# A change to a kernel

A Trainium2 kernel in raw Bass. Each change is traced through the code before it is run; then its result is given, and at the end why.

## The inputs

From the reference program:

~~~python
kernel_name = 'mk_gps_d1_gnn_r8_78e2d6'
~~~

The reference program's inputs, by name, type and shape:

~~~text
x: float32 [2500, 256]
src: int32 [42500]
dst: int32 [42500]
L0_gnn_W0: float32 [512, 256]
L0_gnn_b0: float32 [256]
L0_gnn_W1: float32 [512, 256]
L0_gnn_b1: float32 [256]
L0_gnn_W2: float32 [512, 256]
L0_gnn_b2: float32 [256]
L0_gnn_Wf: float32 [1024, 256]
L0_gnn_bf: float32 [256]
L0_mix_w_qkv: float32 [256, 768]
L0_mix_b_qkv: float32 [768]
L0_mix_kln_g: float32 [32]
L0_mix_kln_b: float32 [32]
L0_mix_vln_g: float32 [32]
L0_mix_vln_b: float32 [32]
L0_mix_w1: float32 [256, 256]
L0_mix_b1: float32 [256]
L0_mix_w2: float32 [256, 256]
L0_mix_b2: float32 [256]
L0_ffn_Wr: float32 [256, 8]
L0_ffn_br: float32 [8]
L0_ffn_ln_g: float32 [8, 256]
L0_ffn_ln_b: float32 [8, 256]
L0_ffn_W1: float32 [8, 256, 1024]
L0_ffn_b1: float32 [8, 1024]
L0_ffn_W2: float32 [8, 1024, 256]
L0_ffn_b2: float32 [8, 256]
~~~

## The kernel

This version passes the check below. Parts that the changes do not touch are left out, as marked.

~~~python
import contextlib
import numpy as np
import concourse.bass as bass
from concourse import mybir
ALU = mybir.AluOpType
ACT = mybir.ActivationFunctionType
AX_X = mybir.AxisListType.X
F32, F16 = mybir.dt.float32, mybir.dt.float16
I32, U32 = mybir.dt.int32, mybir.dt.uint32
P = 128
N = 2500
D = 256
KD = D // P
NT = (N + P - 1) // P
NP = NT * P
LAST = N - (NT - 1) * P
NC = NP // 512
E_ALL = 42500
NOWHERE = 4095
GW = 16
NG = NP // GW
GB = NG // 2
STEP = 16
WIN = 3 * P
NWIN = 2688
NS = NWIN // P
EC = (E_ALL + P - 1) // P
KEYS = NT * GW
PASSES = (E_ALL + WIN - 1) // WIN
GC = 512 // GW
SETS = 4
HEADS = 8
HC = D // HEADS
NE = 8
H = 1024
KH = H // P
TOPK = 2
NB = (TOPK * N + NE * (P - 1)) // P
SLOTS = NB * P
EPS = 1e-5
WS = 64.0
AT_B = NT * NP * 2
HALF = KD * NP * 2
def split_memory(mem):
    def view(off, dims, dt):
        size = 4 if dt in (F32, I32, U32) else 2
        n = int(np.prod(dims))
        v = mem[:, off // 2:(off + n * size) // 2]
        if dt != F16:
            v = v.bitcast(dt)
        if len(dims) == 2:
            v = v.rearrange("p (a b) -> p a b", b=dims[1])
        elif len(dims) == 3:
            v = v.rearrange("p (a b c) -> p a b c", b=dims[1], c=dims[2])
        elif len(dims) == 4:
            v = v.rearrange("p (a b c d) -> p a b c d", b=dims[1], c=dims[2], d=dims[3])
        return v
    return view
def build(nc, I, out):
    ctx = contextlib.ExitStack()
    with ctx:
        ctx.enter_context(nc.allow_non_contiguous_dma(reason="small parameter rows"))
        TOP = 211968
        mem = ctx.enter_context(nc.sbuf_tensor("mem", [P, TOP // 2], F16))
        view = split_memory(mem)
        ps = ctx.enter_context(nc.psum_tensor("ps", [P, 8, 512], F32))
        names = {}
        def S(name):
            if name not in names:
                names[name] = ctx.enter_context(nc.semaphore(name))
            return names[name]
        xslots = nc.dram_tensor("xslots", (SLOTS, D), F32).ap()
        yslots = nc.dram_tensor("yslots", (SLOTS, D), F32).ap()
        off = 0
        at = view(0, [NC * NT, 512], F16)
        ht_hi = view(AT_B, [KD, NP], F16)
# ... lines 77 to 82 left out
        ACC_B = AT_B + 4 * HALF
        acc = view(ACC_B, [NT, D], F32)
        WR_B = ACC_B + NT * D * 4
# ... lines 86 to 95 left out
        RC_B = WR_B + 24576
# ... lines 97 to 105 left out
        C_B = RC_B + 15360
# ... lines 107 to 109 left out
        ident = view(C_B, [P], F32)
# ... lines 111 to 114 left out
        mv = view(C_B + 2112, [NT, 2], F32)
        rstd = view(C_B + 2304, [NT], F32)
# ... lines 117 to 122 left out
        eps = view(C_B + 2464, [1], F32)
# ... lines 124 to 134 left out
        nmr = view(C_B + 2560, [NT], F32)
        std = view(C_B + 2640, [NT], F32)
        R_B = C_B + 2720 + 768
# ... lines 138 to 140 left out
        def temp(dims, dt):
            v = view(spot[0], dims, dt)
            spot[0] += -(-int(np.prod(dims)) * (2 if dt == F16 else 4) // 32) * 32
            assert spot[0] <= end[0]
            return v
        CHUNK = NT * 512 * 2
# ... lines 147 to 151 left out
        wkvc = temp([KD, 512], F32)
# ... lines 153 to 181 left out
        sk = temp([KD], F32)
        kst = temp([4, 16], F32)
        kst2 = temp([4, 16], F32)
        zero = temp([D], F32)
        ka, kb, kc, klo = (view(i * 3072, [2, WIN], F32) for i in range(4))
        ki = view(4 * 3072, [2, WIN], I32)
        st6 = view(R_B, [NT, 6], F32)
        EW = 16384
        w_e = [[view(EW * e, [KD, H], F16), view(EW * e + 4096, [KD, H], F16),
                view(EW * e + 8192, [KH, D], F16), view(EW * e + 12288, [KH, D], F16)] for e in range(NE)]
        W1_HI, W1_LO, W2_HI, W2_LO = (i * 2048 for i in range(4))
        EWN = EW // 2
        b2_all = view(NE * EW, [NE, D], F32)
        ew_raw = [view(8192 * i + 12288, [2048], F32) for i in range(2 * NE)]
        assert 8192 * (2 * NE - 1) + 12288 + 8192 <= ACC_B
        RAW_IN_AT = (AT_B - 12288) // 8192
        rt = [RC_B]
        def small(dims, dt=F32):
            v = view(rt[0], dims, dt)
            rt[0] += -(-int(np.prod(dims)) * 4 // 32) * 32
            return v
        logit, mx = small([NT, NE]), small([NT, NE])
        hot1, hot2, hot12 = small([NT, NE]), small([NT, NE]), small([NT, NE])
        top = small([NT, NE], U32)
        assert rt[0] <= RC_B + 12288
        rt[0] = R_B
        tot_a, tot_b, rank = small([NT, NE]), small([NT, NE]), small([NT, NE])
        topf = small([NT, 2])
        slot_f, slot = small([TOPK, NT]), small([TOPK, NT], U32)
        wgt = small([TOPK, NT])
        nblk, cum, cum2, base = small([NE]), small([NE]), small([NE]), small([NE])
        nblk_i = small([NE], I32)
        valid = small([1])
        blk = small([NB])
        blk_e = small([NB], I32)
        assert rt[0] <= TOP, rt[0]
        wr, br = view(R_B + 4096, [KD, NE], F32), view(R_B + 4096 + 64, [NE], F32)
        blk_ge = view(RC_B + 12288, [NB, NE], F32)
        xn2 = view(WR_B, [NT, D], F32)
        yT = view(RC_B + 12288, [2, KD, P], F32)
        xe = view(WR_B, [KD, P], F32)
        xe_hi, xe_lo = view(WR_B + 1024, [2, KD, P], F16), view(WR_B + 2048, [2, KD, P], F16)
        hf = view(WR_B + 3072, [2, KH, P], F32)
        h_hi, h_lo = view(WR_B + 11264, [2, KH, P], F16), view(WR_B + 15360, [2, KH, P], F16)
        x_in, y_out = view(WR_B + 19456, [2, D], F32), view(WR_B + 21504, [2, D], F32)
        w1_now = view(WR_B + 23552, [2, 2, KD, H], F16)
        assert WR_B + 23552 + 16384 <= C_B
        y1, y2 = view(0, [NT, D], F32), view(NT * D * 4, [NT, D], F32)
        PHASES1 = 3
        NPAIR = NB // 2
        BIAS_DMAS = 8
        X_PARTS = ((0, 6), (6, 13), (13, NT - 1))
        DEG_BANK = (0, 1, 4, 2, 3)
        X_BANK = (2, 3, 6, 7)
        G_BATCH, G_FOLD, G_H1, G_OUT = (8, 4, 4), (8, 4, 4), 4, 4
        OUT_BANK = (2, 3, 5)
# ... lines 238 to 242 left out
        BANK = (2, 3, 0, 1)
        def barrier(e):
            NBAR_i[e] = NBAR_i.get(e, 0) + 1
            e.drain().then_inc(S("phase"), 1)
            e.wait_ge(S("phase"), 5 * NBAR_i[e])
        NBAR_i = {}
        def unsorted(e):
            return e.value_load(bad[0:1, 0:1], min_val=0, max_val=1 << 20)
        block = ctx.enter_context(nc.Block())
        HALF_LIST = [(wd_hi[:, l], wd_lo[:, l], stg[:, l, 0:2]) for l in range(3)]
        HALF_LIST += [(wbf_hi[:, l, :, w], wbf_lo[:, l, :, w], stg[:, l, 2 + 2 * w:4 + 2 * w]) for l in range(3) for w in range(2)]
        HALF_LIST += [(wf3_hi, wf3_lo, stg3), (w2_hi, w2_lo, stgw2), (wkv_hi, wkv_lo, wkvc)]
        NSPLIT = len(HALF_LIST)
        def heads(v, first, n=8):
            return v.rearrange("p (h c) -> p h c", c=HC)
        def bc(v, dims):
            return v.to_broadcast(dims)
        @block.sync
        def _(sp):
            x = I["x"]
            sp.dma_start(samp_i, I["dsamp"]).then_inc(S("samp_in"), 16)
            sp.dma_start(pair, I["dpair"]).then_inc(S("pair_in"), 16)
            for q, (t0, t1) in enumerate(X_PARTS):
                sp.dma_start(acc[:, t0:t1, :], x[t0 * P:t1 * P, :].rearrange("(t p) d -> p t d", p=P)).then_inc(S(f"x_in{q}"), 16)
            sp.wait_ge(S("pad0"), 1)
            sp.dma_start(acc[0:LAST, NT - 1, :], x[(NT - 1) * P:N, :]).then_inc(S(f"x_in{len(X_PARTS) - 1}"), 16)
            sp.dma_start(wqkv, I["L0_mix_w_qkv"].rearrange("(r p) d -> p r d", p=P)).then_inc(S("wqkv_in"), 16)
            sp.dma_start(w1, I["L0_mix_w1"].rearrange("(r p) d -> p r d", p=P)).then_inc(S("w1_in"), 16)
            for l in range(3):
                sp.dma_start(stg[:, l, 0:4, :], I[f"L0_gnn_W{l}"].rearrange("(r p) d -> p r d", p=P)).then_inc(S("w_in"), 16)
                sp.dma_start(stg[:, l, 4:6, :], I["L0_gnn_Wf"][l * D:(l + 1) * D, :].rearrange("(r p) d -> p r d", p=P)).then_inc(S("w_in"), 16)
            sp.dma_start(stg3, I["L0_gnn_Wf"][3 * D:4 * D, :].rearrange("(r p) d -> p r d", p=P)).then_inc(S("w_in"), 16)
            sp.dma_start(stgw2, I["L0_mix_w2"].rearrange("(r p) d -> p r d", p=P)).then_inc(S("w_in"), 16)
            sp.wait_ge(S("consts"), 1)
            sp.wait_ge(S("wkvc"), 1)
            sp.dma_start(xslots.rearrange("(b p) d -> p b d", p=P), zero.rearrange("p (b d) -> p b d", b=1).to_broadcast([P, NB, D])).then_inc(S("slots_zero"), 16)
            sp.wait_ge(S("slots_zero"), 16)
            barrier(sp)
            with sp.If(unsorted(sp) > 0):
                with sp.Fori(0, PASSES) as q:
                    sp.wait_ge(S("any_read"), q + 1)
                    for tab, dst in ((I["srcw"], any_s), (I["dstw"], any_d)):
                        sp.dma_start(dst[0:GB], tab[bass.ds(q * (WIN // STEP), 1), :].to_broadcast([GB, WIN])).then_inc(S("any_in"), 16)
            sp.nop()
            barrier(sp)
            sp.dma_start(wr, I["L0_ffn_Wr"].rearrange("(k p) e -> p k e", p=P)).then_inc(S("wr_in"), 16)
            sp.dma_start(br, I["L0_ffn_br"].partition_broadcast(P)).then_inc(S("wr_in"), 16)
            sp.wait_ge(S("agg"), 3 * NC)
            for i in range(2 * NE):
                e, w = divmod(i, 2)
                if i == RAW_IN_AT:
                    sp.wait_ge(S("f3"), NT)
                src = (I["L0_ffn_W1"], I["L0_ffn_W2"])[w][e].rearrange("(k p) n -> p k n", p=P)
                sp.dma_start(ew_raw[i].rearrange("p (k n) -> p k n", k=(KD, KH)[w]), src).then_inc(S(f"ew_in{e}"), 16)
            barrier(sp)
            sp.wait_ge(S("ew_lo"), 2 * NE)
            sp.dma_start(b2_all, I["L0_ffn_b2"].rearrange("e d -> (e d)").partition_broadcast(P)).then_inc(S("b2_in"), 16)
            barrier(sp)
            def load(b, u):
                sp.wait_ge(S("e_turned"), b + 1)
                sp.dma_start(x_in[:, u], xslots[bass.ds(b * P, P), :]).then_inc(S(f"e_x{u}"), 16)
            load(0, 0)
            load(1, 1)
            with sp.Fori(0, NPAIR - 1) as bb:
                for u in range(2):
                    load(2 * bb + 2 + u, u)
            load(NB - 1, 0)
            barrier(sp)
            for t in range(NT):
                n = P if t < NT - 1 else LAST
                sp.wait_ge(S("final"), t + 1)
                sp.dma_start(out[t * P:t * P + n, :], acc[0:n, t, :]).then_inc(S("out"), 16)
            sp.wait_ge(S("out"), 16 * NT)
        @block.gpsimd
        def _(pool):
            pool.memset(ident, 0.0)
# ... lines 319 to 322 left out
            pool.memset(kv_n[:, :, D + P:D + P + 1], 1.0)
            pool.memset(kv_n[:, :, D + 2 * P + 1:D + 2 * P + 2], 1.0)
            pool.memset(blockdiag, 1.0 / N)
            pool.memset(zero, 0.0)
            pool.memset(stack, 0.0)
            pool.memset(eps, EPS).then_inc(S("fill"), 1)
            pool.iota(bounds, [[GW, NG + 2]], base=0, channel_multiplier=0, allow_small_or_imprecise_dtypes=True)
# ... lines 330 to 353 left out
            pool.tensor_tensor(acc, acc, xn, ALU.add).then_inc(S("acc"), 1)
            pool.wait_ge(S("bias_in"), 16 * BIAS_DMAS)
            pool.tensor_tensor(bout[:, 0], bout[:, 0], bout[:, 1], ALU.add).then_inc(S("acc"), 1)
            pool.wait_ge(S("acc"), 2)
            pool.tensor_tensor(acc, acc, bout[:, 0:1, :].to_broadcast([P, NT, D]), ALU.add).then_inc(S("acc"), 1)
# ... lines 359 to 375 left out
                        pool.tensor_tensor(tmp_p[:, f], tmp_p[:, f], has[:, c * 512:(c + 1) * 512], ALU.mult).then_inc(S("own_has"), 1)
            barrier(pool)
            pool.iota(blk, [[1, NB]], base=0, channel_multiplier=0, allow_small_or_imprecise_dtypes=True)
            pool.iota(valid, [[0, 1]], base=0, channel_multiplier=1, allow_small_or_imprecise_dtypes=True).then_inc(S("blk"), 1)
            pool.wait_ge(S("slots"), 1)
            pool.wait_ge(S("slots_zero"), 16)
            for t in range(NT):
                n = P if t < NT - 1 else LAST
                pool.wait_ge(S("xn2"), t + 1)
                for q in range(TOPK):
                    pool.indirect_dma_start(out=xslots, out_offset=bass.IndirectOffsetOnAxis(ap=slot[0:n, q, t:t + 1], axis=0),
                                            in_=xn2[0:n, t, :], in_offset=None).then_inc(S("scattered"), 16)
            pool.wait_ge(S("scattered"), 16 * NT * TOPK)
            barrier(pool)
            def store(b, u):
                pool.wait_ge(S("e_out"), b + 3)
                pool.dma_start(yslots[bass.ds(b * P, P), :], y_out[:, u]).then_inc(S(f"e_y{u}"), 16)
            with pool.Fori(0, NPAIR) as bb:
                for u in range(2):
                    store(2 * bb + u, u)
            store(NB - 1, 0)
            pool.wait_ge(S("e_y0"), 16 * (NPAIR + 1))
            pool.wait_ge(S("e_y1"), 16 * NPAIR)
            barrier(pool)
            for t in range(NT):
                n = P if t < NT - 1 else LAST
                for q, y_ in enumerate((y1, y2)):
                    pool.indirect_dma_start(out=y_[0:n, t, :], out_offset=None, in_=yslots,
                                            in_offset=bass.IndirectOffsetOnAxis(ap=slot[0:n, q, t:t + 1], axis=0)).then_inc(S(f"y_in{t // 2}"), 16)
        @block.vector
        def _(v):
            steps = [0]
            def step(ins):
                steps[0] += 1
                ins.then_inc(S("v_step"), 1)
                v.wait_ge(S("v_step"), steps[0])
# ... lines 412 to 646 left out
                    ins = v.bn_aggr(mv[:, t - 2, :], st6[:, t - 2, :])
            ins.then_inc(S("stats"), 1)
            barrier(v)
            v.wait_ge(S("std"), 2)
            step(v.reciprocal(rstd, std))
            for t in range(NT):
                v.tensor_scalar(xn2[:, t, :], acc[:, t, :], mv[:, t, 0:1], rstd[:, t:t + 1], ALU.subtract, ALU.mult).then_inc(S("y"), 1)
            for t in range(NT):
                v.wait_ge(S("y"), t + 1)
                v.bn_stats(st6[:, t, :], xn2[:, t, :]).then_inc(S("bn2"), 1)
# ... lines 657 to 661 left out
            v.wait_ge(S("std"), 3)
            step(v.reciprocal(rstd, std))
            v.scalar_tensor_tensor(nmr, mv[:, :, 0], -1.0, rstd, ALU.mult, ALU.mult).then_inc(S("nmr"), 1)
            v.wait_ge(S("logits"), NT)
            v.wait_ge(S("wr_in"), 32)
            step(v.tensor_tensor(logit, ps[:, 2, 0:NT * NE].rearrange("p (t e) -> p t e", e=NE),
                                 br.rearrange("p (o e) -> p o e", o=1).to_broadcast([P, NT, NE]), ALU.add))
# ... lines 669 to 710 left out
            step(v.tensor_tensor(hot2, hot2, rank, ALU.mult))
            v.tensor_reduce(slot_f[:, 0], hot1, AX_X, ALU.add)
            step(v.tensor_reduce(slot_f[:, 1], hot2, AX_X, ALU.add))
            v.tensor_copy(slot, slot_f).then_inc(S("slots"), 1)
            step(v.tensor_tensor(blk_ge, blk.rearrange("p (b o) -> p b o", o=1).to_broadcast([P, NB, NE]),
                                 cs.rearrange("p (o e) -> p o e", o=1).to_broadcast([P, NB, NE]), ALU.is_ge))
            step(v.tensor_reduce(blk, blk_ge, AX_X, ALU.add))
            v.tensor_scalar(blk_e, blk, float(NE - 1), None, ALU.min).then_inc(S("blk_e"), 1)
            v.wait_ge(S("blk_e"), 1)
            v.wait_ge(S("wexp"), 1)
            step(v.tensor_scalar(wgt[:, 0], wgt[:, 1], 1.0, None, ALU.add))
            step(v.reciprocal(wgt[:, 0], wgt[:, 0]))
            step(v.tensor_tensor(wgt[:, 1], wgt[:, 1], wgt[:, 0], ALU.mult))
            for i in range(2 * NE):
                e, w = divmod(i, 2)
                v.wait_ge(S("ew_hi"), i + 1)
                if i:
                    v.wait_ge(S("ew_lo"), i)
                v.scalar_tensor_tensor(w_e[e][2 * w + 1].rearrange("p k n -> p (k n)"), ew_raw[i], WS,
                                       w_e[e][2 * w].rearrange("p k n -> p (k n)"), ALU.mult, ALU.subtract).then_inc(S("ew_lo"), 1)
            v.sem_inc(S("e_xe"), 2)
            v.sem_inc(S("e_lo"), 2)
            v.sem_inc(S("e_out"), 2)
            barrier(v)
            def widen(b, u):
                e = v.value_load(blk_e[0:1, bass.ds(b, 1)], min_val=0, max_val=NE - 1)
                v.wait_ge(S("e_turned"), b + 3)
                v.wait_ge(S("e_h"), b + 1)
                v.wait_ge(S("e_xe"), b + 2)
                for k in range(KD):
                    gcol, bcol = cols[:, bass.ds(64 + KD * e + k, 1)], cols[:, bass.ds(80 + KD * e + k, 1)]
                    ins = v.tensor_scalar(xe[:, k], ps[:, 4 + u, k * P:(k + 1) * P], gcol, bcol, ALU.mult, ALU.add)
                ins.then_inc(S("e_xf"), 1)
                v.wait_ge(S("e_xf"), b + 1)
                v.tensor_copy(xe_hi[:, u], xe).then_inc(S("e_xw"), 1)
                v.wait_ge(S("e_xw"), b + 1)
                v.tensor_tensor(xe_lo[:, u], xe, xe_hi[:, u], ALU.subtract).then_inc(S("e_xe"), 1)
            def fetch(b, u):
                e = v.value_load(blk_e[0:1, bass.ds(b, 1)], min_val=0, max_val=NE - 1)
                v.wait_ge(S("e_h"), b + 1)
                v.tensor_copy(w1_now[:, u].rearrange("p s k h -> p (s k h)"), mem[:, bass.ds(e * EWN + W1_HI, 2 * KD * H)]).then_inc(S("e_w1"), 1)
            def low(b, u):
                v.wait_ge(S("e_hi"), b + 1)
                v.tensor_tensor(h_lo[:, u], hf[:, u], h_hi[:, u], ALU.subtract).then_inc(S("e_lo"), 1)
            def result(b, bb, u):
                e = v.value_load(blk_e[0:1, bass.ds(b, 1)], min_val=0, max_val=NE - 1)
                v.wait_ge(S("e_yp"), b + 3)
                if bb is not None:
                    v.wait_ge(S(f"e_y{u}"), 16 * bb)
                v.scalar_tensor_tensor(y_out[:, u:u + 1], ps[:, 6 + u:7 + u, 0:D], 1.0 / WS, b2_all[:, bass.ds(e, 1), :], ALU.mult, ALU.add).then_inc(S("e_out"), 1)
# ... lines 761 to 766 left out
            def two_blocks(bb, stores):
                fetch(2 * bb + 2, 0)
                widen(2 * bb + 2, 0)
                low(2 * bb + 1, 1)
                result(2 * bb, stores, 0)
                fetch(2 * bb + 3, 1)
                widen(2 * bb + 3, 1)
                low(2 * bb + 2, 0)
                result(2 * bb + 1, stores, 1)
            two_blocks(0, None)
            with v.Fori(1, NPAIR - 1) as bb:
                two_blocks(bb, bb)
            widen(NB - 1, 0)
            fetch(NB - 1, 0)
            low(NB - 2, 1)
            result(NB - 3, NPAIR - 1, 0)
            low(NB - 1, 0)
            result(NB - 2, NPAIR - 1, 1)
            result(NB - 1, NPAIR, 0)
            barrier(v)
            for t in range(NT):
                n = P if t < NT - 1 else LAST
                v.wait_ge(S(f"y_in{t // 2}"), 32 * TOPK)
                step(v.scalar_tensor_tensor(acc[0:n, t], y1[0:n, t], wgt[0:n, 0, t:t + 1], acc[0:n, t], ALU.mult, ALU.add))
                v.scalar_tensor_tensor(acc[0:n, t], y2[0:n, t], wgt[0:n, 1, t:t + 1], acc[0:n, t], ALU.mult, ALU.add).then_inc(S("final"), 1)
        @block.scalar
        def _(a):
# ... lines 794 to 823 left out
            def counts(g0, n):
                c = g0 // GC
                with a.Fori(0, n // SETS) as k:
                    for u in range(SETS):
                        a.wait_ge(S("grp_sum"), SETS * k + (g0 + u + 1 + SETS))
                        a.activation(at[:, c * NT:(c + 1) * NT, bass.ds(GW * SETS * k + GW * (g0 + u - c * GC), GW)],
                                     ps[:, 6 + u % 2, 0:KEYS].rearrange("p (s d) -> p s d", d=GW), ACT.Copy).then_inc(S("grp_free"), 1)
# ... lines 831 to 861 left out
                if f == 1:
                    counts(H10 + G_H1 * c, G_H1)
            a.wait_ge(S("h1_lo"), 2 * NC)
            a.wait_ge(S("slots_zero"), 16)
            for i in range(NT // 2):
                counts(OUT0 + G_OUT * i, G_OUT)
            counts(LAST0, NG - LAST0)
# ... lines 869 to 895 left out
            barrier(a)
            a.wait_ge(S("stats"), 2)
            a.activation(std, mv[:, :, 1], ACT.Sqrt, bias=eps[:, 0:1]).then_inc(S("std"), 1)
            for t in range(NT):
                a.wait_ge(S("yT"), t + 1)
                if t >= 2:
                    a.wait_ge(S("logits"), t - 1)
                a.activation(yT[:, t % 2], ps[:, t % 2, 0:D].rearrange("p (k n) -> p k n", k=KD), ACT.Copy).then_inc(S("yT_in"), 1)
            a.wait_ge(S("stats"), 3)
            a.wait_ge(S("y"), NT)
            a.activation(std, mv[:, :, 1], ACT.Sqrt, bias=eps[:, 0:1]).then_inc(S("std"), 1)
            a.wait_ge(S("nmr"), 1)
            for t in range(NT):
                a.activation(xn2[:, t, :], xn2[:, t, :], ACT.Identity, bias=nmr[:, t:t + 1], scale=rstd[:, t:t + 1]).then_inc(S("xn2"), 1)
            a.wait_ge(S("diff"), 1)
            a.activation(wgt[:, 1], wgt[:, 1], ACT.Exp).then_inc(S("wexp"), 1)
            for i in range(2 * NE):
                e, w = divmod(i, 2)
                a.wait_ge(S(f"ew_in{e}"), 32)
                if i >= 2:
                    a.wait_ge(S("ew_lo"), i - 1)
                a.activation(w_e[e][2 * w].rearrange("p k n -> p (k n)"), ew_raw[i], ACT.Copy, scale=WS).then_inc(S("ew_hi"), 1)
            a.sem_inc(S("e_gelu"), 2)
            barrier(a)
            a.preload_act_table(ACT.Gelu)
            def gelu(b, u):
                e = a.value_load(blk_e[0:1, bass.ds(b, 1)], min_val=0, max_val=NE - 1)
                a.wait_ge(S("e_h"), b + 3)
                a.wait_ge(S("e_lo"), b + 1)
                for j in range(KH):
                    ins = a.activation(hf[:, u, j], ps[:, 2 * u + j // 4, (j % 4) * P:(j % 4 + 1) * P], ACT.Gelu,
                                       bias=cols[:, bass.ds(KH * e + j, 1)], scale=1.0 / WS)
                ins.then_inc(S("e_gelu"), 1)
                a.wait_ge(S("e_gelu"), b + 3)
                a.wait_ge(S("e_yp"), b + 1)
                a.activation(h_hi[:, u], hf[:, u], ACT.Copy).then_inc(S("e_hi"), 1)
            with a.Fori(0, NPAIR) as bb:
                gelu(2 * bb, 0)
                gelu(2 * bb + 1, 1)
            gelu(NB - 1, 0)
            barrier(a)
        @block.tensor
        def _(pe):
            def three(out_, w_hi, w_lo, x_hi, x_lo, first, last):
                pe.matmul(out_, w_hi, x_hi, start=first, stop=False)
                pe.matmul(out_, w_hi, x_lo, start=False, stop=False)
                return pe.matmul(out_, w_lo, x_hi, start=False, stop=last)
# ... lines 943 to 980 left out
            def sums(g0, n):
                with pe.Fori(0, n // SETS) as k:
                    for u in range(SETS):
                        pe.wait_ge(S("hot"), SETS * k + (g0 + u + 2))
                        pe.wait_ge(S("grp_free"), SETS * k + (g0 + u + 1))
                        for j in range(3):
                            ins = pe.matmul(ps[:, 6 + u % 2, 0:KEYS], src_hot[:, u // 2, :, 3 * (u % 2) + j], key_hot[:, u, j, :], start=j == 0, stop=j == 2)
                        ins.then_inc(S("grp_sum"), 1)
            def degrees(c):
                pe.wait_ge(S("grp_free"), GC * (c + 1) + 2)
                for s_ in range(NT):
                    pe.matmul(ps[:, DEG_BANK[c], :], onesq, at[:, c * NT + s_, :], start=s_ == 0, stop=s_ == NT - 1)
# ... lines 993 to 995 left out
            def keys_values(b):
                if b:
                    pe.wait_ge(S("kv_z"), b)
                for t in range(4):
                    o = (4 * b + t) * P
                    for k in range(KD):
                        ins = three(ps[:, t, :], ht_hi[:, k, o:o + P], ht_lo[:, k, o:o + P], wkv_hi[:, k], wkv_lo[:, k], k == 0, k == KD - 1)
                ins.then_inc(S("kv"), 1)
# ... lines 1004 to 1134 left out
                ins.then_inc(S("f3"), 1)
            barrier(pe)
            pe.wait_ge(S("wr_in"), 32)
            for t in range(NT + 1):
                if t < NT:
                    pe.wait_ge(S("y"), t + 1)
                    if t >= 2:
                        pe.wait_ge(S("yT_in"), t - 1)
                    for k in range(KD):
                        ins = pe.transpose(ps[:, t % 2, k * P:(k + 1) * P], xn2[:, t, k * P:(k + 1) * P], ident)
                    ins.then_inc(S("yT"), 1)
                if t:
                    pe.wait_ge(S("yT_in"), t)
                    for k in range(KD):
                        ins = pe.matmul(ps[:, 2, (t - 1) * NE:t * NE], yT[:, (t - 1) % 2, k], wr[:, k], start=k == 0, stop=k == KD - 1)
                    ins.then_inc(S("logits"), 1)
            pe.wait_ge(S("hot12"), 1)
            h12 = hot12.rearrange("p t e -> p (t e)")
            pe.matmul(ps[:, 3, 0:NT * NE], below, h12, start=True, stop=True)
            pe.matmul(ps[:, 4, 0:NT * NE], ones, h12, start=True, stop=True).then_inc(S("ranks"), 1)
            pe.sem_inc(S("e_turned"), 2)
            pe.sem_inc(S("e_h"), 2)
            pe.sem_inc(S("e_yp"), 2)
            barrier(pe)
            def turn(b, bb, u):
                pe.wait_ge(S(f"e_x{u}"), 16 * (bb + 1))
                pe.wait_ge(S("e_xe"), b + 1)
                for k in range(KD):
                    ins = pe.transpose(ps[:, 4 + u, k * P:(k + 1) * P], x_in[:, u, k * P:(k + 1) * P], ident)
                ins.then_inc(S("e_turned"), 1)
            def hidden(b, u):
                pe.wait_ge(S("e_w1"), b + 1)
                pe.wait_ge(S("e_xe"), b + 3)
                pe.wait_ge(S("e_gelu"), b + 1)
                for j in range(KH):
                    for k in range(KD):
                        js = slice(j * P, (j + 1) * P)
                        ins = three(ps[:, 2 * u + j // 4, (j % 4) * P:(j % 4 + 1) * P], w1_now[:, u, 0, k, js], w1_now[:, u, 1, k, js],
                                    xe_hi[:, u, k], xe_lo[:, u, k], k == 0, k == KD - 1)
                ins.then_inc(S("e_h"), 1)
            def outward(b, u):
                e = pe.value_load(blk_e[0:1, bass.ds(b, 1)], min_val=0, max_val=NE - 1)
                pe.wait_ge(S("e_lo"), b + 3)
                pe.wait_ge(S("e_out"), b + 1)
                for j in range(KH):
                    o = e * EWN + j * D
                    ins = three(ps[:, 6 + u, 0:D], h_hi[:, u, j], h_lo[:, u, j], mem[:, bass.ds(o + W2_HI, D)], mem[:, bass.ds(o + W2_LO, D)],
                                j == 0, j == KH - 1)
                ins.then_inc(S("e_yp"), 1)
# ... lines 1184 to 1190 left out
                turn(2 * bb + 3, bb + 1, 1)
                hidden(2 * bb + 2, 0)
                outward(2 * bb + 1, 1)
            turn(NB - 1, NPAIR, 0)
            hidden(NB - 2, 1)
            outward(NB - 3, 0)
            hidden(NB - 1, 0)
            outward(NB - 2, 1)
            outward(NB - 1, 0)
            barrier(pe)
def lay_out(inputs):
    arrays = {k: np.ascontiguousarray(v) for k, v in inputs.items() if k not in ("src", "dst")}
    src, dst = np.asarray(inputs["src"]), np.asarray(inputs["dst"])
    size = STEP * (NWIN - 1) + WIN
    src_p = np.concatenate([src, np.zeros(size - E_ALL, src.dtype)])
    dst_p = np.concatenate([dst, np.full(size - E_ALL, NOWHERE, dst.dtype)])
    arrays["srcw"] = np.stack([src_p[i:i + WIN] for i in range(0, STEP * NWIN, STEP)])
    arrays["dstw"] = np.stack([dst_p[i:i + WIN] for i in range(0, STEP * NWIN, STEP)])
    arrays["dsamp"] = np.ascontiguousarray(dst_p[:STEP * NWIN:STEP].reshape(P, NS))
    arrays["dpair"] = np.stack([dst_p[i:i + EC + 1] for i in range(0, EC * P, EC)])
    return arrays
def kernel(**inputs):
# ... lines 1213 to 1216 left out
    aps = {k: nc.dram_tensor(k, a.shape, mybir.dt.from_np(a.dtype), kind="ExternalInput").ap() for k, a in arrays.items()}
    out = nc.dram_tensor("out", (N, D), F32, kind="ExternalOutput").ap()
# ... lines 1219 to 1222 left out
~~~

## The check

Each version is built for the chip and then run in the instruction-level simulator with its race detector on. The run must end, and the outputs must be finite and agree with the reference within bounds. A version can fail by a data race, a semaphore race, a deadlock, NaN or inf, wrong values, a read of memory that it has not written, or a refusal by the build. The simulator fills memory that was never written with NaN and refuses most reads of bytes that still belong to an earlier tile. The race detector takes semaphore waits and drains, with what follows from them, as order. Queue order serves between TensorE's matmuls and transposes, except in the row-tile case below; on another engine it does not order a compute instruction's write after an earlier compute instruction's read, whatever the distance. It also counts as data races, when nothing orders them, two engines on one PSUM bank and 32-partition quadrant, reads included; two matmuls from different row tiles of one tiling mode into one bank and quadrant; and two Pool instructions in which different Q7 cores both read or both write the same 16 partitions, the cores being counted from each operand's start partition. A wait on an engine's compute instruction covers its earlier compute instructions. Most reads of SBUF or PSUM bytes last written under another tensor's name are refused, padding included.

## Change 1, to the kernel above

~~~diff
--- before.py
+++ after.py
@@ -37,6 +37,7 @@
 TOPK = 2
 NB = (TOPK * N + NE * (P - 1)) // P
 SLOTS = NB * P
+NB_MAIN = 44
 EPS = 1e-5
 WS = 64.0
 AT_B = NT * NP * 2
@@ -69,8 +70,8 @@
             if name not in names:
                 names[name] = ctx.enter_context(nc.semaphore(name))
             return names[name]
-        xslots = nc.dram_tensor("xslots", (SLOTS, D), F32).ap()
-        yslots = nc.dram_tensor("yslots", (SLOTS, D), F32).ap()
+        xrows = nc.dram_tensor("xrows", (NP, D), F32).ap()
+        yrows = nc.dram_tensor("yrows", (TOPK * NP + SLOTS, D), F32).ap()
         off = 0
         at = view(0, [NC * NT, 512], F16)
         ht_hi = view(AT_B, [KD, NP], F16)
@@ -182,7 +183,6 @@
         sk = temp([KD], F32)
         kst = temp([4, 16], F32)
         kst2 = temp([4, 16], F32)
-        zero = temp([D], F32)
         ka, kb, kc, klo = (view(i * 3072, [2, WIN], F32) for i in range(4))
         ki = view(4 * 3072, [2, WIN], I32)
         st6 = view(R_B, [NT, 6], F32)
@@ -203,22 +203,31 @@
         logit, mx = small([NT, NE]), small([NT, NE])
         hot1, hot2, hot12 = small([NT, NE]), small([NT, NE]), small([NT, NE])
         top = small([NT, NE], U32)
-        assert rt[0] <= RC_B + 12288
+        iota_pos, iota_blk, y_free, node = small([P]), small([NB]), small([NB]), small([TOPK, NT])
+        TQ = 4 * TOPK
+        place_hot = [view(WR_B + 20480, [TQ, P], F32), small([TQ, P])]
+        blk_hot = [small([TQ, NB]), small([TQ, NB])]
+        slot_i, place_f, slot_blk = small([TOPK, NT], I32), small([TOPK, NT]), small([TOPK, NT])
+        found, second, unused = small([NB]), small([NB]), small([NB])
+        assert rt[0] <= RC_B + 13824
         rt[0] = R_B
         tot_a, tot_b, rank = small([NT, NE]), small([NT, NE]), small([NT, NE])
         topf = small([NT, 2])
-        slot_f, slot = small([TOPK, NT]), small([TOPK, NT], U32)
+        slot_f, slot = small([TOPK, NT]), small([TOPK, NT], I32)
         wgt = small([TOPK, NT])
         nblk, cum, cum2, base = small([NE]), small([NE]), small([NE]), small([NE])
         nblk_i = small([NE], I32)
         valid = small([1])
         blk = small([NB])
         blk_e = small([NB], I32)
-        assert rt[0] <= TOP, rt[0]
+        blk_n = small([1], I32)
+        x_row, y_row = small([NB], U32), small([NB], U32)
+        assert rt[0] <= R_B + 4096, rt[0]
+        assert NB_MAIN % 2 == 0
         wr, br = view(R_B + 4096, [KD, NE], F32), view(R_B + 4096 + 64, [NE], F32)
-        blk_ge = view(RC_B + 12288, [NB, NE], F32)
+        blk_ge = view(RC_B + 13824, [NB, NE], F32)
         xn2 = view(WR_B, [NT, D], F32)
-        yT = view(RC_B + 12288, [2, KD, P], F32)
+        yT = view(WR_B + 20480, [2, 2 * KD, P], F32)
         xe = view(WR_B, [KD, P], F32)
         xe_hi, xe_lo = view(WR_B + 1024, [2, KD, P], F16), view(WR_B + 2048, [2, KD, P], F16)
         hf = view(WR_B + 3072, [2, KH, P], F32)
@@ -228,8 +237,10 @@
         assert WR_B + 23552 + 16384 <= C_B
         y1, y2 = view(0, [NT, D], F32), view(NT * D * 4, [NT, D], F32)
         PHASES1 = 3
-        NPAIR = NB // 2
+        NPAIR = NB_MAIN // 2
         BIAS_DMAS = 8
+        STD_AT = 3
+        EARLY = 8
         X_PARTS = ((0, 6), (6, 13), (13, NT - 1))
         DEG_BANK = (0, 1, 4, 2, 3)
         X_BANK = (2, 3, 6, 7)
@@ -248,6 +259,8 @@
         NBAR_i = {}
         def unsorted(e):
             return e.value_load(bad[0:1, 0:1], min_val=0, max_val=1 << 20)
+        def blocks(e):
+            return e.value_load(blk_n[0:1, 0:1], min_val=0, max_val=NB)
         block = ctx.enter_context(nc.Block())
         HALF_LIST = [(wd_hi[:, l], wd_lo[:, l], stg[:, l, 0:2]) for l in range(3)]
         HALF_LIST += [(wbf_hi[:, l, :, w], wbf_lo[:, l, :, w], stg[:, l, 2 + 2 * w:4 + 2 * w]) for l in range(3) for w in range(2)]
@@ -273,10 +286,6 @@
                 sp.dma_start(stg[:, l, 4:6, :], I["L0_gnn_Wf"][l * D:(l + 1) * D, :].rearrange("(r p) d -> p r d", p=P)).then_inc(S("w_in"), 16)
             sp.dma_start(stg3, I["L0_gnn_Wf"][3 * D:4 * D, :].rearrange("(r p) d -> p r d", p=P)).then_inc(S("w_in"), 16)
             sp.dma_start(stgw2, I["L0_mix_w2"].rearrange("(r p) d -> p r d", p=P)).then_inc(S("w_in"), 16)
-            sp.wait_ge(S("consts"), 1)
-            sp.wait_ge(S("wkvc"), 1)
-            sp.dma_start(xslots.rearrange("(b p) d -> p b d", p=P), zero.rearrange("p (b d) -> p b d", b=1).to_broadcast([P, NB, D])).then_inc(S("slots_zero"), 16)
-            sp.wait_ge(S("slots_zero"), 16)
             barrier(sp)
             with sp.If(unsorted(sp) > 0):
                 with sp.Fori(0, PASSES) as q:
@@ -295,24 +304,28 @@
                 src = (I["L0_ffn_W1"], I["L0_ffn_W2"])[w][e].rearrange("(k p) n -> p k n", p=P)
                 sp.dma_start(ew_raw[i].rearrange("p (k n) -> p k n", k=(KD, KH)[w]), src).then_inc(S(f"ew_in{e}"), 16)
             barrier(sp)
+            for q in range(NC):
+                sp.wait_ge(S("xn2"), 4 * (q + 1))
+                sp.dma_start(xrows[q * 512:(q + 1) * 512, :].rearrange("(t p) d -> p t d", p=P), xn2[:, 4 * q:4 * q + 4, :]).then_inc(S("xrows"), 16)
             sp.wait_ge(S("ew_lo"), 2 * NE)
             sp.dma_start(b2_all, I["L0_ffn_b2"].rearrange("e d -> (e d)").partition_broadcast(P)).then_inc(S("b2_in"), 16)
             barrier(sp)
-            def load(b, u):
-                sp.wait_ge(S("e_turned"), b + 1)
-                sp.dma_start(x_in[:, u], xslots[bass.ds(b * P, P), :]).then_inc(S(f"e_x{u}"), 16)
-            load(0, 0)
-            load(1, 1)
-            with sp.Fori(0, NPAIR - 1) as bb:
-                for u in range(2):
-                    load(2 * bb + 2 + u, u)
-            load(NB - 1, 0)
             barrier(sp)
-            for t in range(NT):
-                n = P if t < NT - 1 else LAST
-                sp.wait_ge(S("final"), t + 1)
-                sp.dma_start(out[t * P:t * P + n, :], acc[0:n, t, :]).then_inc(S("out"), 16)
-            sp.wait_ge(S("out"), 16 * NT)
+            for c in range(NC):
+                for q, y_ in enumerate((y1, y2)):
+                    rows = min(512, N - c * 512)
+                    full = rows // P
+                    r0 = q * NP + c * 512
+                    sp.dma_start(y_[:, 4 * c:4 * c + full, :], yrows[r0:r0 + full * P, :].rearrange("(t p) d -> p t d", p=P)).then_inc(S(f"y_in{c}"), 16)
+                    if rows % P:
+                        sp.dma_start(y_[0:LAST, NT - 1, :], yrows[r0 + full * P:r0 + rows, :]).then_inc(S(f"y_in{c}"), 16)
+            for c in range(NC):
+                sp.wait_ge(S("final"), 4 * (c + 1))
+                if c < NC - 1:
+                    sp.dma_start(out[c * 512:(c + 1) * 512, :].rearrange("(t p) d -> p t d", p=P), acc[:, 4 * c:4 * c + 4, :]).then_inc(S("out"), 16)
+            sp.dma_start(out[4 * (NC - 1) * P:(NT - 1) * P, :].rearrange("(t p) d -> p t d", p=P), acc[:, 4 * (NC - 1):NT - 1, :]).then_inc(S("out"), 16)
+            sp.dma_start(out[(NT - 1) * P:N, :], acc[0:LAST, NT - 1, :]).then_inc(S("out"), 16)
+            sp.wait_ge(S("out"), 16 * (NC + 1))
         @block.gpsimd
         def _(pool):
             pool.memset(ident, 0.0)
@@ -323,7 +336,6 @@
             pool.memset(kv_n[:, :, D + P:D + P + 1], 1.0)
             pool.memset(kv_n[:, :, D + 2 * P + 1:D + 2 * P + 2], 1.0)
             pool.memset(blockdiag, 1.0 / N)
-            pool.memset(zero, 0.0)
             pool.memset(stack, 0.0)
             pool.memset(eps, EPS).then_inc(S("fill"), 1)
             pool.iota(bounds, [[GW, NG + 2]], base=0, channel_multiplier=0, allow_small_or_imprecise_dtypes=True)
@@ -376,32 +388,37 @@
                         pool.tensor_tensor(tmp_p[:, f], tmp_p[:, f], has[:, c * 512:(c + 1) * 512], ALU.mult).then_inc(S("own_has"), 1)
             barrier(pool)
             pool.iota(blk, [[1, NB]], base=0, channel_multiplier=0, allow_small_or_imprecise_dtypes=True)
+            pool.iota(iota_pos, [[1, P]], base=0, channel_multiplier=0, allow_small_or_imprecise_dtypes=True)
+            pool.iota(iota_blk, [[1, NB]], base=0, channel_multiplier=0, allow_small_or_imprecise_dtypes=True)
+            pool.iota(y_free, [[P, NB]], base=TOPK * NP + 1, channel_multiplier=1, allow_small_or_imprecise_dtypes=True)
+            pool.iota(node, [[NP, TOPK], [P, NT]], base=1, channel_multiplier=1, allow_small_or_imprecise_dtypes=True)
             pool.iota(valid, [[0, 1]], base=0, channel_multiplier=1, allow_small_or_imprecise_dtypes=True).then_inc(S("blk"), 1)
-            pool.wait_ge(S("slots"), 1)
-            pool.wait_ge(S("slots_zero"), 16)
-            for t in range(NT):
-                n = P if t < NT - 1 else LAST
-                pool.wait_ge(S("xn2"), t + 1)
-                for q in range(TOPK):
-                    pool.indirect_dma_start(out=xslots, out_offset=bass.IndirectOffsetOnAxis(ap=slot[0:n, q, t:t + 1], axis=0),
-                                            in_=xn2[0:n, t, :], in_offset=None).then_inc(S("scattered"), 16)
-            pool.wait_ge(S("scattered"), 16 * NT * TOPK)
             barrier(pool)
-            def store(b, u):
+            def gather(b):
+                pool.wait_ge(S("e_turned"), b + 1)
+                pool.indirect_dma_start(out=x_in[:, b % 2], out_offset=None, in_=xrows,
+                                        in_offset=bass.IndirectOffsetOnAxis(ap=x_row[:, b:b + 1], axis=0)).then_inc(S(f"e_x{b % 2}"), 16)
+            def scatter(b):
                 pool.wait_ge(S("e_out"), b + 3)
-                pool.dma_start(yslots[bass.ds(b * P, P), :], y_out[:, u]).then_inc(S(f"e_y{u}"), 16)
-            with pool.Fori(0, NPAIR) as bb:
-                for u in range(2):
-                    store(2 * bb + u, u)
-            store(NB - 1, 0)
-            pool.wait_ge(S("e_y0"), 16 * (NPAIR + 1))
-            pool.wait_ge(S("e_y1"), 16 * NPAIR)
+                pool.indirect_dma_start(out=yrows, out_offset=bass.IndirectOffsetOnAxis(ap=y_row[:, b:b + 1], axis=0),
+                                        in_=y_out[:, b % 2], in_offset=None).then_inc(S(f"e_y{b % 2}"), 16)
+            pool.wait_ge(S("xrows"), 16 * NC)
+            for b in range(4):
+                gather(b)
+            for b in range(NB_MAIN):
+                if b + 4 < NB_MAIN:
+                    gather(b + 4)
+                scatter(b)
+            for u in range(2):
+                pool.wait_ge(S(f"e_y{u}"), 16 * NPAIR)
+            with pool.If(blocks(pool) > NB_MAIN):
+                for b in range(NB_MAIN, NB):
+                    gather(b)
+                    scatter(b)
+                pool.wait_ge(S("e_y0"), 16 * ((NB + 1) // 2))
+                pool.wait_ge(S("e_y1"), 16 * (NB // 2))
+            pool.nop()
             barrier(pool)
-            for t in range(NT):
-                n = P if t < NT - 1 else LAST
-                for q, y_ in enumerate((y1, y2)):
-                    pool.indirect_dma_start(out=y_[0:n, t, :], out_offset=None, in_=yslots,
-                                            in_offset=bass.IndirectOffsetOnAxis(ap=slot[0:n, q, t:t + 1], axis=0)).then_inc(S(f"y_in{t // 2}"), 16)
         @block.vector
         def _(v):
             steps = [0]
@@ -647,10 +664,16 @@
                     ins = v.bn_aggr(mv[:, t - 2, :], st6[:, t - 2, :])
             ins.then_inc(S("stats"), 1)
             barrier(v)
+            def low_weights(i):
+                e, w = divmod(i, 2)
+                v.wait_ge(S("ew_hi"), i + 1)
+                if i:
+                    v.wait_ge(S("ew_lo"), i)
+                v.scalar_tensor_tensor(w_e[e][2 * w + 1].rearrange("p k n -> p (k n)"), ew_raw[i], WS,
+                                       w_e[e][2 * w].rearrange("p k n -> p (k n)"), ALU.mult, ALU.subtract).then_inc(S("ew_lo"), 1)
             v.wait_ge(S("std"), 2)
             step(v.reciprocal(rstd, std))
-            for t in range(NT):
-                v.tensor_scalar(xn2[:, t, :], acc[:, t, :], mv[:, t, 0:1], rstd[:, t:t + 1], ALU.subtract, ALU.mult).then_inc(S("y"), 1)
+            v.scalar_tensor_tensor(nmr, mv[:, :, 0], -1.0, rstd, ALU.mult, ALU.mult).then_inc(S("nmr"), 1)
             for t in range(NT):
                 v.wait_ge(S("y"), t + 1)
                 v.bn_stats(st6[:, t, :], xn2[:, t, :]).then_inc(S("bn2"), 1)
@@ -662,7 +685,9 @@
             v.wait_ge(S("std"), 3)
             step(v.reciprocal(rstd, std))
             v.scalar_tensor_tensor(nmr, mv[:, :, 0], -1.0, rstd, ALU.mult, ALU.mult).then_inc(S("nmr"), 1)
-            v.wait_ge(S("logits"), NT)
+            for i in range(EARLY):
+                low_weights(i)
+            v.wait_ge(S("logits"), NT // 2)
             v.wait_ge(S("wr_in"), 32)
             step(v.tensor_tensor(logit, ps[:, 2, 0:NT * NE].rearrange("p (t e) -> p t e", e=NE),
                                  br.rearrange("p (o e) -> p o e", o=1).to_broadcast([P, NT, NE]), ALU.add))
@@ -711,23 +736,44 @@
             step(v.tensor_tensor(hot2, hot2, rank, ALU.mult))
             v.tensor_reduce(slot_f[:, 0], hot1, AX_X, ALU.add)
             step(v.tensor_reduce(slot_f[:, 1], hot2, AX_X, ALU.add))
-            v.tensor_copy(slot, slot_f).then_inc(S("slots"), 1)
+            step(v.tensor_copy(slot_i, slot_f))
+            v.tensor_scalar(slot, slot_i, 7, None, ALU.logical_shift_right)
+            step(v.tensor_scalar(slot_i, slot_i, P - 1, None, ALU.bitwise_and))
+            v.tensor_copy(slot_blk, slot)
+            step(v.tensor_copy(place_f, slot_i))
+            for c in range(NC):
+                hot_p = place_hot[c % 2].rearrange("p (q t) n -> p q t n", q=TOPK)
+                hot_b = blk_hot[c % 2].rearrange("p (q t) n -> p q t n", q=TOPK)
+                def spread(col, n):
+                    return col[:, :, 4 * c:4 * c + 4].rearrange("p q (t o) -> p q t o", o=1).to_broadcast([P, TOPK, 4, n])
+                def along(row, n):
+                    return row.rearrange("p (q t n) -> p q t n", q=1, t=1).to_broadcast([P, TOPK, 4, n])
+                if c >= 2:
+                    v.wait_ge(S("found"), c - 1)
+                step(v.tensor_tensor(hot_b, along(iota_blk, NB), spread(slot_blk, NB), ALU.is_equal))
+                v.tensor_tensor(hot_p, along(iota_pos, P), spread(place_f, P), ALU.is_equal)
+                v.tensor_tensor(hot_b, hot_b, spread(node, NB), ALU.mult).then_inc(S("place"), 1)
+                low_weights(EARLY + c)
             step(v.tensor_tensor(blk_ge, blk.rearrange("p (b o) -> p b o", o=1).to_broadcast([P, NB, NE]),
                                  cs.rearrange("p (o e) -> p o e", o=1).to_broadcast([P, NB, NE]), ALU.is_ge))
             step(v.tensor_reduce(blk, blk_ge, AX_X, ALU.add))
-            v.tensor_scalar(blk_e, blk, float(NE - 1), None, ALU.min).then_inc(S("blk_e"), 1)
+            v.tensor_scalar(blk_e, blk, float(NE - 1), None, ALU.min)
+            v.tensor_copy(blk_n, cs[:, NE - 1:NE]).then_inc(S("blk_e"), 1)
+            v.wait_ge(S("found"), NC)
+            step(v.tensor_copy(found, ps[:, 5, 0:NB]))
+            v.tensor_scalar(second, found, NP + 0.5, -float(NP), ALU.is_gt, ALU.mult)
+            step(v.tensor_scalar(unused, found, 0.5, None, ALU.is_lt))
+            step(v.tensor_tensor(unused, unused, y_free, ALU.mult))
+            step(v.tensor_tensor(second, second, found, ALU.add))
+            v.scalar_tensor_tensor(y_row, found, -1.0, unused, ALU.add, ALU.add)
+            step(v.tensor_scalar(x_row, second, -1.0, 0.0, ALU.add, ALU.max))
             v.wait_ge(S("blk_e"), 1)
             v.wait_ge(S("wexp"), 1)
             step(v.tensor_scalar(wgt[:, 0], wgt[:, 1], 1.0, None, ALU.add))
             step(v.reciprocal(wgt[:, 0], wgt[:, 0]))
             step(v.tensor_tensor(wgt[:, 1], wgt[:, 1], wgt[:, 0], ALU.mult))
-            for i in range(2 * NE):
-                e, w = divmod(i, 2)
-                v.wait_ge(S("ew_hi"), i + 1)
-                if i:
-                    v.wait_ge(S("ew_lo"), i)
-                v.scalar_tensor_tensor(w_e[e][2 * w + 1].rearrange("p k n -> p (k n)"), ew_raw[i], WS,
-                                       w_e[e][2 * w].rearrange("p k n -> p (k n)"), ALU.mult, ALU.subtract).then_inc(S("ew_lo"), 1)
+            for i in range(EARLY + NC, 2 * NE):
+                low_weights(i)
             v.sem_inc(S("e_xe"), 2)
             v.sem_inc(S("e_lo"), 2)
             v.sem_inc(S("e_out"), 2)
@@ -776,17 +822,21 @@
             two_blocks(0, None)
             with v.Fori(1, NPAIR - 1) as bb:
                 two_blocks(bb, bb)
-            widen(NB - 1, 0)
-            fetch(NB - 1, 0)
-            low(NB - 2, 1)
-            result(NB - 3, NPAIR - 1, 0)
-            low(NB - 1, 0)
-            result(NB - 2, NPAIR - 1, 1)
-            result(NB - 1, NPAIR, 0)
+            low(NB_MAIN - 1, 1)
+            result(NB_MAIN - 2, NPAIR - 1, 0)
+            result(NB_MAIN - 1, NPAIR - 1, 1)
+            with v.If(blocks(v) > NB_MAIN):
+                for b in range(NB_MAIN, NB):
+                    fetch(b, b % 2)
+                    widen(b, b % 2)
+                    low(b, b % 2)
+                    result(b, b // 2, b % 2)
+            v.nop()
             barrier(v)
             for t in range(NT):
                 n = P if t < NT - 1 else LAST
-                v.wait_ge(S(f"y_in{t // 2}"), 32 * TOPK)
+                if t % 4 == 0:
+                    v.wait_ge(S(f"y_in{t // 4}"), 16 * TOPK * (1 if t < NT - 4 else 2))
                 step(v.scalar_tensor_tensor(acc[0:n, t], y1[0:n, t], wgt[0:n, 0, t:t + 1], acc[0:n, t], ALU.mult, ALU.add))
                 v.scalar_tensor_tensor(acc[0:n, t], y2[0:n, t], wgt[0:n, 1, t:t + 1], acc[0:n, t], ALU.mult, ALU.add).then_inc(S("final"), 1)
         @block.scalar
@@ -862,7 +912,6 @@
                 if f == 1:
                     counts(H10 + G_H1 * c, G_H1)
             a.wait_ge(S("h1_lo"), 2 * NC)
-            a.wait_ge(S("slots_zero"), 16)
             for i in range(NT // 2):
                 counts(OUT0 + G_OUT * i, G_OUT)
             counts(LAST0, NG - LAST0)
@@ -896,25 +945,32 @@
             barrier(a)
             a.wait_ge(S("stats"), 2)
             a.activation(std, mv[:, :, 1], ACT.Sqrt, bias=eps[:, 0:1]).then_inc(S("std"), 1)
-            for t in range(NT):
-                a.wait_ge(S("yT"), t + 1)
-                if t >= 2:
-                    a.wait_ge(S("logits"), t - 1)
-                a.activation(yT[:, t % 2], ps[:, t % 2, 0:D].rearrange("p (k n) -> p k n", k=KD), ACT.Copy).then_inc(S("yT_in"), 1)
-            a.wait_ge(S("stats"), 3)
-            a.wait_ge(S("y"), NT)
-            a.activation(std, mv[:, :, 1], ACT.Sqrt, bias=eps[:, 0:1]).then_inc(S("std"), 1)
             a.wait_ge(S("nmr"), 1)
             for t in range(NT):
-                a.activation(xn2[:, t, :], xn2[:, t, :], ACT.Identity, bias=nmr[:, t:t + 1], scale=rstd[:, t:t + 1]).then_inc(S("xn2"), 1)
-            a.wait_ge(S("diff"), 1)
-            a.activation(wgt[:, 1], wgt[:, 1], ACT.Exp).then_inc(S("wexp"), 1)
-            for i in range(2 * NE):
+                a.activation(xn2[:, t, :], acc[:, t, :], ACT.Identity, bias=nmr[:, t:t + 1], scale=rstd[:, t:t + 1]).then_inc(S("y"), 1)
+            def high_weights(i):
                 e, w = divmod(i, 2)
                 a.wait_ge(S(f"ew_in{e}"), 32)
                 if i >= 2:
                     a.wait_ge(S("ew_lo"), i - 1)
                 a.activation(w_e[e][2 * w].rearrange("p k n -> p (k n)"), ew_raw[i], ACT.Copy, scale=WS).then_inc(S("ew_hi"), 1)
+            for h in range(NT // 2):
+                if h == STD_AT:
+                    a.wait_ge(S("stats"), 3)
+                    a.activation(std, mv[:, :, 1], ACT.Sqrt, bias=eps[:, 0:1]).then_inc(S("std"), 1)
+                elif 1 <= h <= EARLY + 1:
+                    high_weights(h - 1 if h < STD_AT else h - 2)
+                a.wait_ge(S("yT"), h + 1)
+                if h >= 2:
+                    a.wait_ge(S("logits"), h - 1)
+                a.activation(yT[:, h % 2], ps[:, h % 2, :].rearrange("p (k n) -> p k n", n=P), ACT.Copy).then_inc(S("yT_in"), 1)
+            a.wait_ge(S("nmr"), 2)
+            for t in range(NT):
+                a.activation(xn2[:, t, :], xn2[:, t, :], ACT.Identity, bias=nmr[:, t:t + 1], scale=rstd[:, t:t + 1]).then_inc(S("xn2"), 1)
+            a.wait_ge(S("diff"), 1)
+            a.activation(wgt[:, 1], wgt[:, 1], ACT.Exp).then_inc(S("wexp"), 1)
+            for i in range(EARLY, 2 * NE):
+                high_weights(i)
             a.sem_inc(S("e_gelu"), 2)
             barrier(a)
             a.preload_act_table(ACT.Gelu)
@@ -932,7 +988,10 @@
             with a.Fori(0, NPAIR) as bb:
                 gelu(2 * bb, 0)
                 gelu(2 * bb + 1, 1)
-            gelu(NB - 1, 0)
+            with a.If(blocks(a) > NB_MAIN):
+                for b in range(NB_MAIN, NB):
+                    gelu(b, b % 2)
+            a.nop()
             barrier(a)
         @block.tensor
         def _(pe):
@@ -1135,23 +1194,32 @@
                 ins.then_inc(S("f3"), 1)
             barrier(pe)
             pe.wait_ge(S("wr_in"), 32)
-            for t in range(NT + 1):
-                if t < NT:
-                    pe.wait_ge(S("y"), t + 1)
-                    if t >= 2:
-                        pe.wait_ge(S("yT_in"), t - 1)
-                    for k in range(KD):
-                        ins = pe.transpose(ps[:, t % 2, k * P:(k + 1) * P], xn2[:, t, k * P:(k + 1) * P], ident)
+            for h in range(NT // 2 + 1):
+                if h < NT // 2:
+                    pe.wait_ge(S("y"), 2 * h + 2)
+                    if h >= 2:
+                        pe.wait_ge(S("yT_in"), h - 1)
+                    for i in range(2 * KD):
+                        t, k = 2 * h + i // KD, i % KD
+                        ins = pe.transpose(ps[:, h % 2, i * P:(i + 1) * P], xn2[:, t, k * P:(k + 1) * P], ident)
                     ins.then_inc(S("yT"), 1)
-                if t:
-                    pe.wait_ge(S("yT_in"), t)
-                    for k in range(KD):
-                        ins = pe.matmul(ps[:, 2, (t - 1) * NE:t * NE], yT[:, (t - 1) % 2, k], wr[:, k], start=k == 0, stop=k == KD - 1)
+                if h:
+                    pe.wait_ge(S("yT_in"), h)
+                    for i in range(2 * KD):
+                        t, k = 2 * (h - 1) + i // KD, i % KD
+                        ins = pe.matmul(ps[:, 2, t * NE:(t + 1) * NE], yT[:, (h - 1) % 2, i], wr[:, k], start=k == 0, stop=k == KD - 1)
                     ins.then_inc(S("logits"), 1)
             pe.wait_ge(S("hot12"), 1)
             h12 = hot12.rearrange("p t e -> p (t e)")
             pe.matmul(ps[:, 3, 0:NT * NE], below, h12, start=True, stop=True)
             pe.matmul(ps[:, 4, 0:NT * NE], ones, h12, start=True, stop=True).then_inc(S("ranks"), 1)
+            for c in range(NC):
+                pe.wait_ge(S("place"), c + 1)
+                for i in range(TQ):
+                    n = P if 4 * c + i % 4 < NT - 1 else LAST
+                    ins = pe.matmul(ps[:, 5, 0:NB], place_hot[c % 2][0:n, i], blk_hot[c % 2][0:n, i],
+                                    start=c == 0 and i == 0, stop=c == NC - 1 and i == TQ - 1)
+                ins.then_inc(S("found"), 1)
             pe.sem_inc(S("e_turned"), 2)
             pe.sem_inc(S("e_h"), 2)
             pe.sem_inc(S("e_yp"), 2)
@@ -1191,12 +1259,15 @@
                 turn(2 * bb + 3, bb + 1, 1)
                 hidden(2 * bb + 2, 0)
                 outward(2 * bb + 1, 1)
-            turn(NB - 1, NPAIR, 0)
-            hidden(NB - 2, 1)
-            outward(NB - 3, 0)
-            hidden(NB - 1, 0)
-            outward(NB - 2, 1)
-            outward(NB - 1, 0)
+            hidden(NB_MAIN - 1, 1)
+            outward(NB_MAIN - 2, 0)
+            outward(NB_MAIN - 1, 1)
+            with pe.If(blocks(pe) > NB_MAIN):
+                for b in range(NB_MAIN, NB):
+                    turn(b, b // 2, b % 2)
+                    hidden(b, b % 2)
+                    outward(b, b % 2)
+            pe.nop()
             barrier(pe)
 def lay_out(inputs):
     arrays = {k: np.ascontiguousarray(v) for k, v in inputs.items() if k not in ("src", "dst")}
~~~

### Trace

**Step 1. Hunks in order.**
- Constants: `NB_MAIN = 44`. N=2500 gives NT=20, NP=2560, LAST=68, NC=5, NB=6016//128=47, and NPAIR goes from 23 to 22.
- DRAM: `xslots` and `yslots` become `xrows` (2560 rows) and `yrows` (5120+6016 rows). `zero` goes.
- Views: `iota_*`, `node`, `place_hot[1]`, `blk_hot`, `slot_i`, `found` and others in RC. `slot` becomes I32. `blk_n`, `x_row`, `y_row` in R_B. `blk_ge` and `yT` move.
- sync: the zero fill goes, `xrows` stores are added, loads leave, and y loads and out stores are batched by 4 tiles.
- gpsimd: iotas, then gather and scatter per block with an If for blocks 44 to 46.
- vector: `low_weights` split, slot arithmetic, one-hots, `found`, row numbers, main-loop tail.
- scalar: xn2 is made here, yT comes in pairs, weights interleave, an If is added.
- tensor: paired transposes, the `found` group in bank 5, tail and If.

**Step 2. Space.** WR_B=163840, RC_B=188416, C_B=203776, R_B=207264. RC smalls: 6·640=3840; +512+192+192+160=4896; +4096=8992; +2·1504=12000; +3·160=12480; +3·192=13056, within 13824. `blk_ge` ends at 13824+1504=15328, within 15360. R_B smalls: 1920+160+320+160+128+32+32+192+192=3136; +32+384=3552, below 4096. `wr` and `br` end at 211456, below 211968. `place_hot[0]` and `yT` both hold WR_B+20480..24576, just past xn2.

**Step 3. Do yT and place_hot[0] collide?** Vector runs `v.wait_ge(S("logits"), NT // 2)`, i.e. 10, before the one-hots. The tenth `logits` increment follows PE's last read of yT, so they do not.

**Step 4. Barriers.** sync now calls two in a row after the b2 load. The block loads formerly stood between them, so its count is unchanged. gpsimd keeps its count too.

**Step 5. xn2 on scalar.** The second nmr write comes after `v.wait_ge(S("y"), t + 1)` up to 20, so scalar's reads of nmr and rstd are done. mv is read by the first nmr instruction and later rewritten by bn_aggr; scalar emits `y` only after `nmr` ≥ 1, so the waits on `y` order it. The in-place rescale of xn2 follows yT ≥ 10 and nmr ≥ 2, which cover the transposes and bn_stats.

**Step 6. yT pairs.** h=0 and 1 run free. At h=5 scalar waits logits ≥ 4, so pair 3, the last user of yT[1], is done. PE waits yT_in ≥ 4 before bank 1. h=9 waits logits ≥ 8. Each is closed.

**Step 7. Weight interleave.** Scalar does i=0,1 at h=1,2, the std at h=3, and i=2..7 at h=4..9. i=2 waits `ew_lo` ≥ 1; vector's `low_weights(0)` follows std 3, given at h=3. No cycle. hi(i) overwrites the second half of raw(i−2), covered by `ew_lo` ≥ i−1; lo(i) overwrites the first half of raw(i−1), covered by `ew_lo` ≥ i and `ew_hi` ≥ i+1.

**Step 8. Slot arithmetic on vector.** The lines are:

`step(v.tensor_copy(slot_i, slot_f))`
`v.tensor_scalar(slot, slot_i, 7, None, ALU.logical_shift_right)`
`step(v.tensor_scalar(slot_i, slot_i, P - 1, None, ALU.bitwise_and))`

The first is waited for, so `slot_i` is complete. The second reads 160 bytes of `slot_i` per partition and has no increment. The third overwrites the same 160 bytes. Does any wait stand between them? `step` calls `ins.then_inc(...)` and only then `v.wait_ge(S("v_step"), steps[0])`, so its wait comes after the third instruction has issued. No semaphore wait or drain lies between the read and the overwrite. Both are Vector instructions, where queue order does not count for a write after an earlier read.

**Step 9. Could the order come otherwise?** The only preceding wait is the step on `tensor_copy`, which covers instructions before the shift. Nor do the bytes differ: both operands are the whole `slot_i`. The Trainium skill's Vector page describes a start-to-start gap between Vector operations and says it is not a data-visibility fence, so the DRAIN offers no counted order. The surrounding code takes care on the same hazard: `widen` waits `e_xe` ≥ b+2 before rewriting `xe`, which Vector itself read. This pair stays unordered on every schedule.

**Step 10. One-hots and found.** c=0,1 use both buffers; c=2 waits found ≥ 1 and c=4 waits found ≥ 3. The `place` increment covers hot_p as an earlier instruction. Bank 5 holds one group with a single start at c=0; vector reads it after found ≥ 5. `[0:n]` drops the 60 padding nodes, whose slot would be meaningless.

**Step 11. Row numbers.** A used slot has found in 1..5060, so y_row is found−1. An unused one gives 5120+128b+p, unique and within 11136. x_row is reduced by 2560 for second choices, and unused slots take row 0, which is written. `second` and `unused` are rewritten only after steps.

**Step 12. Block loop.** `gather(0)` needs e_turned ≥ 1, and the seed is 2. Mid trip b=20: gather(24) waits for turn(22), which PE reaches before outward(20), so scatter(20) is not needed. Final trips: gather(43) at b=39, scatter(43) at b=43. result(42) waits e_y0 ≥ 336, which is 21 scatters. The If waits 16·24 and 16·23, matching 47 blocks. xn2 bytes stay safe from early reuse because gathers wait `xrows` ≥ 80 and turn and widen follow them. PE's prologue lines are partly left out.

**Step 13. Tail.** y_in4 takes four DMAs, 64, matching 16·2·2. Out stores number 4+2=6, matching NC+1. The pool waits on e_y before the barrier order yrows.

**Step 14. Forecast.** Counts, space, blocks and waits elsewhere close. The one open access is the `bitwise_and` write of `slot_i` behind the shift's read, on Vector, with nothing between them. It lies on the unconditional path before the expert blocks, so the forecast is a data race there.

Verdict before the run: it fails with a data race (chance of passing: 5 in 100).

### Result

The version passed the check.

## Why change 1 passed

A near version deadlocked:

~~~text
DeadlockException: Deadlock detected!
simulate(): machine quiescent with 25 timeline(s) still parked — deadlock:
  Core 0: ACT waits for DVE, DVE waits for ACT.
  The program has branches, so an instruction said to be still to come may never run.
  Core 0: ACT is stuck at I-5557 (Activation, kernel.py:956): ew_lo (Sem125) is 0 and must be >= 1. DVE I-3049 (TensorScalarPtr, kernel.py:672) would add 1, but comes 2 instructions after I-3045, where DVE is stuck; 15 more instructions would add to it.
  Core 0: DVE is stuck at I-3045 (Reciprocal, kernel.py:686): std (Sem161) is 2 and must be >= 3. ACT I
~~~

From that version to this one:

~~~diff
--- before.py
+++ after.py
@@ -240,5 +240,5 @@
         NPAIR = NB_MAIN // 2
         BIAS_DMAS = 8
-        STD_AT = 5
+        STD_AT = 3
         EARLY = 8
         X_PARTS = ((0, 6), (6, 13), (13, NT - 1))
~~~

The weak place is the scalar loop that mixes `high_weights` with the square root Vector needs. `STD_AT = 3` keeps it right. At h=1 and h=2 scalar runs `high_weights(0)` and `(1)`, which do not wait on `ew_lo`. At h=3 it issues the activation that raises `std` to 3. Only at h=4 does `high_weights(2)` wait for `ew_lo` ≥ 1. Vector takes `v.wait_ge(S("std"), 3)` first, and only then `low_weights(0)` gives that 1. `stats` 3 does not close a cycle through the printed lines, since all 20 `y` increments precede the loop.

With `STD_AT = 5`, h=3 still takes `h - 1`, so `high_weights(2)` stands before the std activation. The message shows both ends: ACT stuck at I-5557 with `ew_lo` 0, needing 1, and DVE stuck at I-3045, the Reciprocal, with `std` 2, needing 3. Its DVE I-3049 would add the 1 but comes later in that queue. The deciding rule comes from the code: each engine runs its stream in order, and each wait needs an increment behind the other's wait.

The later indices hold too: i=2 to 7 fall at h=4 to 9, before scalar's wait on `diff`.

The trace in hindsight. Steps 8 and 9 went wrong. They quote `step(v.tensor_scalar(slot_i, slot_i, P - 1, None, ALU.bitwise_and))` after the shift's read of `slot_i` and conclude a race "on every schedule". They are right that no wait is printed between the two. The passing version still has this pair, and the run did not report it. That does not refute the check's sentence that queue order does not order a write after an earlier read there. Nothing printed says why this pair is accepted, so the cause stays unclear and the printed code alone would not have shown it.

The Trainium skill's Vector page was also stretched. Its measured warning about DRAIN concerns reads of fresh writes, not a write following a read. The pass settles nothing about the chip.

Step 7 had the real risk right, with the correct counts. It did not ask how far `STD_AT` could move: 3 is the last value that comes before the first `ew_lo` wait. Recounting the other steps finds no false number.

To carry over. When one engine's loop interleaves work that waits on a second engine with a result the second engine needs first, list the loop's order trip by trip and check that the result is issued before the first such wait.
